# A change to a kernel

A Trainium2 kernel in raw Bass. Each change is traced through the code before it is run; then its result is given, and at the end why.

## The inputs

From the reference program:

~~~python
kernel_name = 'mk_gnn_preln_d2_gnn_r32_c0e4cc'
~~~

The reference program's inputs, by name, type and shape:

~~~text
x: float32 [3125, 256]
src: int32 [53125]
dst: int32 [53125]
edge_type_16: int32 [53125]
L0_gnn_U: float32 [4, 256, 16]
L0_gnn_Dmat: float32 [256, 256]
L0_gnn_head_w: float32 [4]
L1_gnn_relvectors: float32 [16, 256]
L1_gnn_w_ih: float32 [768, 256]
L1_gnn_w_hh: float32 [768, 256]
L1_gnn_b_ih: float32 [768]
L1_gnn_b_hh: float32 [768]
~~~

## The kernel

This version passes the check below. Parts that the changes do not touch are left out, as marked.

~~~python
import concourse.bass as bass
from concourse import mybir
from contextlib import ExitStack
FRONT = 192
PAD_NODE = 1 << 20
WINDOW = 125
TILES = 18
BIG = 1.0e30
HALO_EDGES = 128
def gnn_kernel(nc, x, edges, U, Dmat, head_w, rel, w_ih, w_hh, b_ih, b_hh, out):
    fp32, int32, bf16 = mybir.dt.float32, mybir.dt.int32, mybir.dt.bfloat16
    ALU, ACT = mybir.AluOpType, mybir.ActivationFunctionType
    AXX = mybir.AxisListType.X
    N, D = x.shape
    K, _, R = U.shape
    KR = K * R
    RELS = rel.shape[0]
    G3 = w_ih.shape[0]
    W, C = WINDOW, TILES
    NW = N // W
    SPAN = C * 128
    EP = edges.shape[1]
    E = EP - FRONT - SPAN - 256
    EF = E // W
    CH = D // 128
    HALO = 3 * HALO_EDGES + 2
    BLOCKS = -(-E // SPAN)
    CHUNKS = [(0, 8), (8, 16), (16, 18)]
    CHUNKS2 = [(0, 8), (8, 16), (16, 18)]
    PAIRS = NW // 2
    EPS, THRESH = 1e-5, 0.5 * 0.1
    assert N == NW * W and NW % 4 == 1 and BLOCKS <= NW and E == EF * W and C == CHUNKS[-1][1]
    ctx = ExitStack()
    with ctx:
        def sb(name, shape, dt=fp32):
            return ctx.enter_context(nc.sbuf_tensor(name, shape, dt))
        def sem(name):
            return ctx.enter_context(nc.semaphore(name))
        zu_table = nc.dram_tensor("zu_table", [N, KR], fp32, kind="Internal").ap()
        h2_table = nc.dram_tensor("h2_table", [N, D], fp32, kind="Internal").ap()
        logit_table = nc.dram_tensor("logit_table", [K, BLOCKS * SPAN], fp32, kind="Internal").ap()
        most_table = nc.dram_tensor("most_table", [N, K], fp32, kind="Internal").ap()
# ... lines 43 to 45 left out
        cnt_rows = sb("cnt_rows", [KR + RELS + 1, N])
        src_col = sb("src_col", [128, NW, C], int32)
        dst_col = sb("dst_col", [128, NW, C])
        kind_col = sb("kind_col", [128, NW, C])
# ... lines 50 to 60 left out
        UV = sb("UV", [KR, D])
        VV = sb("VV", [128, CH, D])
        shared = sb("shared", [128, 2 * C * D])
        SH = shared[:, :]
        def part(p, at, n, dt=fp32):
            v = SH[0:p, at:at + n]
            return v if dt == fp32 else v.bitcast(dt)
        rows_i = part(3 * C, 0, NW * 128, int32)
        rows_f = part(3 * C, NW * 128, NW * 128)
# ... lines 70 to 74 left out
        ohT = part(W, 2 * SPAN, SPAN // 2).bitcast(bf16)
        zs = [part(128, 3 * SPAN + h * C * KR, C * KR) for h in range(2)]
        assert 3 * SPAN + 2 * C * KR <= 2 * C * D
        any_dst_row, any_row, any_mask, any_masked = (part(W, n * SPAN, SPAN, dt) for n, dt in
# ... lines 79 to 81 left out
        any_near = part(128, 2 * BLOCKS * C, BLOCKS * C)
        hg = [part(128, h * C * D, C * D).rearrange("p (j d) -> p j d", j=C) for h in range(2)]
        setup = sb("setup", [128, 3536])
        def carve(region, p, sizes):
            at, views = 0, []
            for q, size in zip(p, sizes):
                n = size if isinstance(size, int) else size[0] * size[1]
                v = region[0:q, at:at + n]
                views.append(v if isinstance(size, int) else v.rearrange("p (a b) -> p a b", a=size[0]))
                at += n
            return views
# ... lines 93 to 95 left out
        SUMS = KR + K + RELS
        layer = sb("layer", [128, 3440])
        zu3 = sb("zu3", [W, 3, KR], bf16)
        rest = sb("rest", [W, 2, KR])
        prod, V, cut = carve(layer, (128, 128, K * C), (C * KR, (C, SUMS), (2, HALO)))
        cntT, h2T, redT, rz, nn, dd, outs = carve(layer, (KR + RELS + 1, 128, 128, W, W, W, W),
                                                  ((2, W), CH * W, CH * W, (2, 2 * D), D, D, (2, D)))
        cnt = sb("cnt", [W, NW])
# ... lines 104 to 133 left out
        most_e = sb("most_e", [128, C * K])
        sidx = sb("sidx", [128, 2, C], int32)
        L = sb("L", [128, C + 2, K])
        runs = sb("runs", [K * C, 2, 256])
# ... lines 138 to 147 left out
        banks = [ctx.enter_context(nc.psum_tensor(f"bank{i}", [128, 512], fp32)) for i in range(8)]
        def ps(i, p, a, b):
            return banks[i][0:p, a:b]
# ... lines 151 to 167 left out
        p_relw = sem("p_relw")
        g_zs = [[sem(f"g_zs{h}{c}") for c in range(3)] for h in range(2)]
        g_h = [[sem(f"g_h{h}{c}") for c in range(4)] for h in range(2)]
        c_pool = sem("c_pool")
        c_ident = sem("c_ident")
# ... lines 173 to 202 left out
        l_dense = sem("l_dense")
        hrow_made = sem("hrow_made")
        hrow_turned = sem("hrow_turned")
        hTw_kept = sem("hTw_kept")
        p_wT = sem("p_wT")
        a_wT = sem("a_wT")
        v_bias = sem("v_bias")
        oht_made = sem("oht_made")
        oh_made = sem("oh_made")
        zu3_made = sem("zu3_made")
        ohk_made = sem("ohk_made")
        cut_raw = sem("cut_raw")
        cut_made = sem("cut_made")
        zd_made = [sem(f"zd_made{c}") for c in range(3)]
        means_made = sem("means_made")
        turned_made = sem("turned_made")
        cnt_kept = sem("cnt_kept")
        prod_made = sem("prod_made")
        L_made = sem("L_made")
        LT_made = sem("LT_made")
        runs_made = sem("runs_made")
        segmax_made = sem("segmax_made")
        mT_made = sem("mT_made")
        dif_made = sem("dif_made")
        P_made = sem("P_made")
        V_made = sem("V_made")
        agg_made = sem("agg_made")
        den_made = sem("den_made")
        meansT_made = sem("meansT_made")
        grad_made = sem("grad_made")
        x1_made = sem("x1_made")
        stat_made = sem("stat_made")
        var_made = sem("var_made")
        ln_made = sem("ln_made")
        rsw_made = sem("rsw_made")
        h2_made = sem("h2_made")
        sidx_made = sem("sidx_made")
        oh2_made = sem("oh2_made")
        red_made = sem("red_made")
        red_kept = sem("red_kept")
        h2T_made = sem("h2T_made")
        h2T_kept = sem("h2T_kept")
        cntT_kept = sem("cntT_kept")
        gates_made = sem("gates_made")
        rz_made = sem("rz_made")
        nn_pre = sem("nn_pre")
        nn_made = sem("nn_made")
        mix = sem("mix")
        out_made = sem("out_made")
        any_in = sem("any_in")
        any_cast = sem("any_cast")
        any_zero = sem("any_zero")
        any_idx = sem("any_idx")
        any_g = sem("any_g")
        any_prod = sem("any_prod")
        any_L_made = sem("any_L_made")
        any_L_out = sem("any_L_out")
        l_any_dst = sem("l_any_dst")
        l_any_row = sem("l_any_row")
        any_masks = sem("any_masks")
        any_tops = sem("any_tops")
        any_most_made = sem("any_most_made")
        any_row_used = sem("any_row_used")
        any_most_out = sem("any_most_out")
        any_dif = sem("any_dif")
        any_P = sem("any_P")
        any_V = sem("any_V")
        any_ohk = sem("any_ohk")
        any_oh = sem("any_oh")
        any_agg_made = sem("any_agg_made")
        any_agg_kept = sem("any_agg_kept")
        any_red_made = sem("any_red_made")
        any_red_kept = sem("any_red_kept")
        CREDIT = 2
        FREE = 1
        SPLIT = 6
        GRP = 512 // (3 * C)
        GROUPS = [(a, min(a + GRP, NW)) for a in range(0, NW, GRP)]
        WC = G3 // 128
        block = ctx.enter_context(nc.Block())
        def flat(t3, t, n):
            f = t3.rearrange("p a b -> p (a b)") if len(t3.shape) == 3 else t3
            return f[:, bass.ds(t * n, n)]
        def windows(eng, body):
            with eng.Fori(0, PAIRS) as i:
                body(2 * i, i, 0)
                body(2 * i + 1, i, 1)
            body(NW - 1, PAIRS, 0)
        def load_rows(eng, a, b, loaded):
            with eng.Fori(a, b) as t:
                first = eng.value_load(starts[0:1, bass.ds(t, 1)], min_val=0, max_val=E)
                rows = edges[0, bass.ds(first + FRONT, SPAN)]
                eng.dma_start(rows_i[:, bass.ds(t * 128, 128)],
                              bass.AP(edges.tensor, rows.offset, [[EP, 3], [128, C], [1, 128]])).then_inc(loaded, 16)
        def overlapped(eng, step):
            step(0, 0, 0, True, False)
            with eng.Fori(0, PAIRS - 1) as i:
                step(2 * i + 1, i, 1, False, False)
                step(2 * i + 2, i + 1, 0, False, False)
            step(NW - 2, PAIRS - 1, 1, False, False)
            step(NW - 1, PAIRS, 0, False, True)
        def way(eng, windowed, by_blocks):
            eng.wait_ge(flag_ready, 1)
            eng.nop(nofuse=True)
            unsuited = eng.value_load(general[0:1, 0:1], min_val=0, max_val=1)
            with eng.If(unsuited < 1):
                windowed()
            with eng.Else():
                by_blocks()
        @block.sync
        def _(sp):
            for off, to, loaded in ((0, dcur, l_dst), (1, dnext, l_next), (HALO_EDGES + 1, dfar, l_next)):
                sp.dma_start(to, edges[1, FRONT + off:FRONT + off + E].rearrange("(p f) -> p f", p=W)).then_inc(loaded, 16)
            for i in range(5):
                a, b = i * NW // 5, (i + 1) * NW // 5
# ... lines 318 to 324 left out
            def load_window(t, h):
                first = sp.value_load(starts[0:1, bass.ds(t, 1)], min_val=0, max_val=E)
                one = edges[1, bass.ds(first + FRONT, SPAN)]
                sp.dma_start(dst_bc[h], bass.AP(edges.tensor, one.offset, [[0, W], [1, SPAN]])).then_inc(l_bc[h], 16)
                hal = edges[1, bass.ds(first + FRONT - 129, (C - 1) * 128 + HALO)]
                sp.dma_start(halo_i[:, h, :], bass.AP(edges.tensor, hal.offset,
                                                      [[128, C], [0, K], [1, HALO]])).then_inc(l_halo[h], 16)
            for i in range(5):
                a, b = i * NW // 5, (i + 1) * NW // 5
                sp.wait_ge(v_zu, b + CREDIT)
                sp.dma_start(zu_table[a * W:b * W, :].rearrange("(t p) d -> p t d", p=W), zus[:, a:b, :]).then_inc(st_zu, 16)
            def load_gru():
                sp.wait_ge(v_head, 6)
                for n, w in enumerate((w_ih, w_hh)):
                    sp.dma_start(wrow[:, n * WC:(n + 1) * WC, :], w.rearrange("(c p) d -> p c d", p=128)).then_inc(l_gru, 16)
                    sp.dma_start(brow[:, n, :], (b_ih, b_hh)[n].rearrange("(a d) -> a d", a=1)).then_inc(l_gru, 16)
                sp.dma_start(rels[:, :], rel).then_inc(l_gru, 16)
            def store_h2(t, h):
                sp.wait_ge(h2_made, t + 1)
                sp.dma_start(h2_table[bass.ds(t * W, W), :], h2s[:, h, :]).then_inc(st_h2, 16)
                sp.wait_ge(st_h2, 16 * (t + 1))
                sp.sem_inc(h2s_free, 1)
            def prefetch(t, h):
                sp.wait_ge(oht_made, t + 1)
                sp.wait_ge(cut_raw, t + 1)
                load_window(t + 2, h)
                store_h2(t, h)
            def load_h2(t, h):
                sp.dma_start(h2s[:, h, :], h2_table[bass.ds(t * W, W), :]).then_inc(l_h2[h], 16)
            def out_window(t, h):
                sp.wait_ge(out_made, t + 1)
                sp.dma_start(out[bass.ds(t * W, W), :], outs[:, h, :]).then_inc(st_out, 16)
                sp.wait_ge(st_out, 16 * (t + 1))
                sp.sem_inc(outs_free, 1)
            def turn(t, h):
                out_window(t, h)
                load_h2(t + 2, h)
            def place_relations():
                sp.wait_ge(v_bias, 3)
                sp.wait_ge(a_relw, 2)
                sp.dma_start(relw[KR:KR + RELS, :], relw_low[:, :]).then_inc(l_bias, 16)
                sp.dma_start(relw[KR + RELS:KR + RELS + 1, :], bfull[:, :]).then_inc(l_bias, 16)
            def second_layer():
                load_h2(0, 0)
                load_h2(1, 1)
                with sp.Fori(0, PAIRS - 1) as i:
                    turn(2 * i, 0)
                    turn(2 * i + 1, 1)
                turn(NW - 3, 0)
                out_window(NW - 2, 1)
                out_window(NW - 1, 0)
                sp.wait_ge(st_out, 16 * NW)
            def windowed():
                load_window(0, 0)
                load_window(1, 1)
                load_gru()
                with sp.Fori(0, PAIRS - 1) as i:
                    prefetch(2 * i, 0)
                    prefetch(2 * i + 1, 1)
                prefetch(NW - 3, 0)
                store_h2(NW - 2, 1)
                store_h2(NW - 1, 0)
                place_relations()
                second_layer()
            def by_blocks():
                load_gru()
                place_relations()
                for n, to in enumerate((src_col[:, 0:BLOCKS, :], any_dst_i, any_kind_i)):
                    sp.dma_start(to, edges[n, FRONT:FRONT + BLOCKS * SPAN].rearrange(
                        "(q p j) -> p q j", p=128, j=C)).then_inc(any_in, 16)
                with sp.Fori(0, BLOCKS) as q:
# ... lines 396 to 401 left out
                    one = edges[1, bass.ds(q * SPAN + FRONT, SPAN)]
                    sp.dma_start(any_dst_row, bass.AP(edges.tensor, one.offset, [[0, W], [1, SPAN]])).then_inc(l_any_dst, 16)
                    for k in range(K):
                        if k:
                            sp.wait_ge(any_row_used, q * K + k + FREE)
                        one = logit_table[k, bass.ds(q * SPAN, SPAN)]
                        sp.dma_start(any_row, bass.AP(logit_table.tensor, one.offset, [[0, W], [1, SPAN]])).then_inc(l_any_row, 16)
                sp.wait_ge(any_most_made, BLOCKS * K * NW + FREE)
                sp.dma_start(most_table.rearrange("(t p) k -> p t k", p=W), any_most[:, :, :]).then_inc(any_most_out, 16)
                with sp.Fori(0, PAIRS) as i:
                    store_h2(2 * i, 0)
                    store_h2(2 * i + 1, 1)
                store_h2(NW - 1, 0)
                second_layer()
            load_rows(sp, *GROUPS[2], l_rows[2])
            sp.wait_ge(a_col, 9)
            way(sp, windowed, by_blocks)
        @block.gpsimd
        def _(pool):
            nc.gpsimd.iota(win_first[:, :], pattern=[[W, NW]], base=0, channel_multiplier=0,
                           allow_small_or_imprecise_dtypes=True).then_inc(c_first, 1)
            nc.gpsimd.memset(ident[:, :], 0.0).then_inc(c_pool, 1)
            nc.gpsimd.iota(iota_w[:, :], pattern=[[1, 128]], base=0, channel_multiplier=0,
                           allow_small_or_imprecise_dtypes=True).then_inc(c_const, 1)
            nc.gpsimd.iota(iota_p[:, :], pattern=[[0, 1]], base=0, channel_multiplier=1,
                           allow_small_or_imprecise_dtypes=True).then_inc(c_const, 1)
            nc.gpsimd.iota(node_id[:, :], pattern=[[W, NW]], base=0, channel_multiplier=1,
                           allow_small_or_imprecise_dtypes=True).then_inc(c_const, 1)
            nc.gpsimd.memset(ones[:, :], 1.0).then_inc(c_const, 1)
            nc.gpsimd.memset(eps_col[:, :], EPS).then_inc(c_const, 1)
            nc.gpsimd.memset(cnt_rows[:, :], 1.0).then_inc(c_const, 1)
            nc.gpsimd.memset(relw_low[:, :], 0.0).then_inc(c_const, 1)
            nc.gpsimd.memset(L[:, :, :], -BIG).then_inc(c_const, 1)
            pool.wait_ge(c_pool, 1)
            nc.gpsimd.affine_select(out=ident[:, :], in_=ident[:, :], compare_op=ALU.not_equal, fill=1.0,
                                    base=0, pattern=[[-1, 128]], channel_multiplier=1).then_inc(c_ident, 1)
            def gather(t, i, h, table, to, width, done, layer):
                if layer == 0:
                    pool.wait_ge(V_made, t + 1)
                else:
                    pool.wait_ge(red_made, t + 1)
                pool.nop(nofuse=True)
                nc.gpsimd.tensor_copy(sidx[:, h, :], flat(src_col[:, :, :], t, C)).then_inc(sidx_made, 1)
                pool.wait_ge(sidx_made, layer * NW + t + 1)
                pool.nop(nofuse=True)
                for c, (a, b) in enumerate((CHUNKS, CHUNKS2)[layer]):
                    for j in range(a, b):
                        nc.gpsimd.indirect_dma_start(
                            out=to(h, j), out_offset=None, in_=table,
                            in_offset=bass.IndirectOffsetOnAxis(ap=sidx[:, h, j:j + 1], axis=0),
                        ).then_inc(done[h][c], 16)
            def windowed():
                pool.wait_ge(a_col, 1)
                pool.wait_ge(st_zu, 16 * 5)
                windows(pool, lambda t, i, h: gather(
                    t, i, h, zu_table, lambda h, j: zs[h][:, j * KR:(j + 1) * KR], KR, g_zs, 0))
                pool.wait_ge(st_h2, 16 * NW)
                windows(pool, lambda t, i, h: gather(
                    t, i, h, h2_table, lambda h, j: hg[h][:, j, :], D, g_h, 1))
            def block_gather(q, n, index, table, to):
                nc.gpsimd.tensor_copy(sidx[:, n % 2, :], index[:, bass.ds(q * C, C)]).then_inc(any_idx, 1)
                def rows():
                    for j in range(C):
                        nc.gpsimd.indirect_dma_start(
                            out=to(j), out_offset=None, in_=table,
                            in_offset=bass.IndirectOffsetOnAxis(ap=sidx[:, n % 2, j:j + 1], axis=0),
                        ).then_inc(any_g, 16)
                return rows
            def by_blocks():
                sources = src_col[:, :, :].rearrange("p q j -> p (q j)")
                pool.wait_ge(st_zu, 16 * 5)
                pool.wait_ge(any_in, 48)
                pool.wait_ge(any_cast, 4)
                with pool.Fori(0, BLOCKS) as q:
                    pool.wait_ge(any_L_made, q + FREE)
                    pool.nop(nofuse=True)
                    a = block_gather(q, 0, sources, zu_table, lambda j: zs[0][:, j * KR:(j + 1) * KR])
                    b = block_gather(q, 1, any_near_i, zu_table, lambda j: zs[1][:, j * KR:(j + 1) * KR])
                    pool.wait_ge(any_idx, 2 * q + 2)
                    pool.nop(nofuse=True)
                    a()
                    b()
                pool.wait_ge(any_most_out, 16)
                with pool.Fori(0, BLOCKS) as q:
                    pool.wait_ge(any_agg_made, q * NW + FREE)
                    pool.nop(nofuse=True)
                    a = block_gather(q, 0, sources, zu_table, lambda j: zs[0][:, j * KR:(j + 1) * KR])
                    b = block_gather(q, 1, any_near_i, most_table, lambda j: most_e[:, j * K:(j + 1) * K])
                    pool.wait_ge(any_idx, 2 * BLOCKS + 2 * q + 2)
                    pool.nop(nofuse=True)
                    a()
                    b()
                pool.wait_ge(st_h2, 16 * NW)
                with pool.Fori(0, BLOCKS) as q:
                    pool.wait_ge(any_red_made, q * NW + FREE)
                    pool.nop(nofuse=True)
                    a = block_gather(q, 0, sources, h2_table, lambda j: hg[0][:, j, :])
                    pool.wait_ge(any_idx, 4 * BLOCKS + q + 1)
                    pool.nop(nofuse=True)
                    a()
            pool.wait_ge(starts_ready, 1)
# ... lines 503 to 505 left out
        def _(dve):
            dve.sem_inc(V_made, CREDIT)
            dve.sem_inc(v_zu, CREDIT)
            dve.wait_ge(c_first, 1)
            nc.vector.tensor_scalar(half_below[:, :], win_first[0:W, :], -0.5, None, ALU.add).then_inc(v_half, 1)
# ... lines 511 to 538 left out
            def turn_h(t, h):
                dve.wait_ge(p_hT, t + 1 + CREDIT)
                nc.vector.tensor_copy(hTs[:, h, :], ps(h, 128, 0, CH * W)).then_inc(v_hT, 1)
            def project(t, h, ahead=True):
                if ahead:
                    turn_h(t + 1, 1 - h)
                dve.wait_ge(p_zub, t + 1)
                dve.nop(nofuse=True)
                nc.vector.tensor_copy(flat(zus[:, :, :], t, KR), ps(2 + h, W, 0, KR)).then_inc(v_zu, 1)
            turn_h(0, 0)
            with dve.Fori(0, PAIRS // 2) as i:
                for n in range(4):
                    project(4 * i + n, n % 2)
# ... lines 552 to 588 left out
            nc.vector.tensor_scalar(UV[:, :], ps(4, KR, 0, D), hst[:, 5:6], None, ALU.mult).then_inc(v_head, 1)
            def one_hots(t, h, layer):
                in0 = iota_w[:, 0:W].unsqueeze(1).broadcast_to([128, C, W])
                col = flat(dst_col[:, :, :], t, C).unsqueeze(2).broadcast_to([128, C, W])
                o = oh[:, h, :].rearrange("p (j w) -> p j w", j=C)
                nc.vector.scalar_tensor_tensor(o, in0, win_first[:, bass.ds(t, 1)], col, ALU.add,
                                               ALU.is_equal).then_inc((oh_made, oh2_made)[layer], 1)
            def target_one_hots(t, i, h):
                dve.wait_ge(l_bc[h], 16 * (i + 1))
                nc.vector.tensor_scalar(ohT, dst_bc[h], node_id[0:W, bass.ds(t, 1)], None, ALU.is_equal).then_inc(oht_made, 1)
            def split_rows(t):
                zt = flat(zus[:, :, :], t, KR)
                nc.vector.tensor_copy(zu3[:, 0, :], zt).then_inc(zu3_made, 1)
                dve.wait_ge(zu3_made, 5 * t + 1)
                nc.vector.tensor_tensor(rest[:, 0, :], zt, zu3[:, 0, :], ALU.subtract).then_inc(zu3_made, 1)
                dve.wait_ge(zu3_made, 5 * t + 2)
                nc.vector.tensor_copy(zu3[:, 1, :], rest[:, 0, :]).then_inc(zu3_made, 1)
                dve.wait_ge(zu3_made, 5 * t + 3)
                nc.vector.tensor_tensor(rest[:, 1, :], rest[:, 0, :], zu3[:, 1, :], ALU.subtract).then_inc(zu3_made, 1)
                dve.wait_ge(zu3_made, 5 * t + 4)
                nc.vector.tensor_copy(zu3[:, 2, :], rest[:, 1, :]).then_inc(zu3_made, 1)
            def find_cuts(i, h):
                dve.wait_ge(l_halo[h], 16 * (i + 1))
                nc.vector.tensor_tensor(cut[:, h, 1:HALO], halo_i[:, h, 1:HALO], halo_i[:, h, 0:HALO - 1],
                                        ALU.not_equal).then_inc(cut_raw, 1)
            def relation_one_hots(t):
                kc = flat(kind_col[:, :, :], t, C).unsqueeze(2).broadcast_to([128, C, RELS])
                io = iota_w[:, 0:RELS].unsqueeze(1).broadcast_to([128, C, RELS])
                nc.vector.tensor_tensor(V[:, :, KR + K:SUMS], io, kc, ALU.is_equal).then_inc(ohk_made, 1)
            def logits(t, i, h, c):
                a, b = CHUNKS[c]
                dve.wait_ge(g_zs[h][c], 16 * (b - a) * (i + 1))
                dve.wait_ge(zd_made[c], t + 1)
                nc.vector.tensor_tensor(prod[:, a * KR:b * KR], zs[h][:, a * KR:b * KR], ps(c, 128, 0, (b - a) * KR),
                                        ALU.mult).then_inc(prod_made, 1)
                dve.wait_ge(prod_made, 3 * t + c + 1)
                nc.vector.tensor_reduce(L[:, 1 + a:1 + b, :],
                                        prod[:, a * KR:b * KR].rearrange("p (j k r) -> p j k r", k=K, r=R),
                                        AXX, ALU.add).then_inc(L_made, 1)
            def biases():
                dve.wait_ge(l_gru, 16 * 5)
                nc.vector.tensor_tensor(bfull[:, 0:2 * D], brow[:, 0, 0:2 * D], brow[:, 1, 0:2 * D], ALU.add).then_inc(v_bias, 1)
                nc.vector.tensor_copy(bfull[:, 2 * D:3 * D], brow[:, 0, 2 * D:3 * D]).then_inc(v_bias, 1)
                nc.vector.tensor_copy(bfull[:, 3 * D:4 * D], brow[:, 1, 2 * D:3 * D]).then_inc(v_bias, 1)
            def attend(t, i, h, first, last):
                logits(t, i, h, 0)
                if not first:
                    renew(t - 1)
                logits(t, i, h, 1)
                if not first:
                    shift(t - 1)
                logits(t, i, h, 2)
                dve.wait_ge(LT_made, t + 1)
                dve.wait_ge(cut_made, t + 1)
                nc.vector.tensor_tensor_scan(runs[:, 0, :], cutf[:, h, 1:2 * HALO_EDGES + 1], ps(3, K * C, 0, 256), -BIG,
                                             ALU.add, ALU.max).then_inc(runs_made, 1)
                nc.vector.tensor_tensor_scan(runs[:, 1, ::-1], cutf[:, h, HALO_EDGES + 2:HALO][:, ::-1],
                                             ps(3, K * C, 128, 384)[:, ::-1],
                                             -BIG, ALU.add, ALU.max).then_inc(runs_made, 1)
                dve.wait_ge(runs_made, 2 * t + 2)
                nc.vector.tensor_tensor(segmax[:, :], runs[:, 0, 128:256], runs[:, 1, 0:128], ALU.max).then_inc(segmax_made, 1)
                ahead = (t + 1, i + h, 1 - h)
                if not last:
                    target_one_hots(*ahead)
                dve.wait_ge(mT_made, t + 1)
                nc.vector.tensor_tensor(dif[:, :], L[:, 1:C + 1, :].rearrange("p j k -> p (j k)"),
                                        ps(4, 128, 0, K * C), ALU.subtract).then_inc(dif_made, 1)
                if not last:
                    split_rows(t + 1)
                dve.wait_ge(P_made, t + 1)
                nc.vector.tensor_tensor(V[:, :, 0:KR].rearrange("p j (k r) -> p j k r", k=K),
                                        zs[h].rearrange("p (j k r) -> p j k r", k=K, r=R),
                                        V[:, :, KR:KR + K].unsqueeze(3).broadcast_to([128, C, K, R]),
                                        ALU.mult).then_inc(V_made, 1)
                if not last:
                    find_cuts(i + h, 1 - h)
                    one_hots(t + 1, 1 - h, 0)
                else:
                    biases()
                dve.wait_ge(agg_made, t + 1)
                weigh(t, ps(5, W, 0, SUMS))
                if not last:
                    relation_one_hots(t + 1)
                keep_means(t)
            def weigh(t, sums):
                nc.vector.tensor_scalar(den[:, 0, :], sums[:, KR:KR + K], 1e-16, None, ALU.add).then_inc(den_made, 1)
                dve.wait_ge(den_made, 2 * t + 1)
                nc.vector.reciprocal(den[:, 1, :], den[:, 0, :]).then_inc(den_made, 1)
                dve.wait_ge(den_made, 2 * t + 2)
                nc.vector.tensor_tensor(means[:, 0:KR].rearrange("p (k r) -> p k r", k=K),
                                        sums[:, 0:KR].rearrange("p (k r) -> p k r", k=K),
                                        den[:, 1, :].unsqueeze(2).broadcast_to([W, K, R]), ALU.mult).then_inc(means_made, 1)
                nc.vector.tensor_copy(means[:, KR:KR + RELS], sums[:, KR + K:SUMS]).then_inc(means_made, 1)
            def keep_means(t):
                dve.wait_ge(turned_made, t + 1)
                dve.wait_ge(cnt_kept, t + 1)
                nc.vector.tensor_copy(meansT[:, :], ps(4, KR + RELS, 0, W)).then_inc(meansT_made, 1)
            def renew(t):
                dve.wait_ge(grad_made, t + 1)
                nc.vector.tensor_scalar(tmp[:, :], ps(6, W, 0, D), THRESH, 0.0, ALU.subtract, ALU.max).then_inc(x1_made, 1)
                dve.wait_ge(x1_made, 2 * t + 1)
                xt = flat(xs[:, :, :], t, D)
                nc.vector.tensor_tensor(xt, xt, tmp[:, :], ALU.add).then_inc(x1_made, 1)
                dve.wait_ge(x1_made, 2 * t + 2)
                dve.nop(nofuse=True)
                nc.vector.bn_stats(stat[:, :], xt).then_inc(stat_made, 1)
                dve.wait_ge(stat_made, t + 1)
                dve.nop(nofuse=True)
                nc.vector.bn_aggr(mvw[:, :], stat[:, :]).then_inc(var_made, 1)
            def shift(t):
                dve.wait_ge(ln_made, 2 * t + 2)
                nc.vector.scalar_tensor_tensor(rsw[:, 2:3], mvw[:, 0:1], -1.0, rsw[:, 1:2], ALU.mult, ALU.mult).then_inc(rsw_made, 1)
            def gru(t, i, h, ahead):
                if ahead:
                    dve.wait_ge(red_made, t + CREDIT)
                    one_hots(t + 1, 1 - h, 1)
                mix_gates(t, h)
            def mix_gates(t, h):
                gate = (5, 3)[h]
                dve.wait_ge(rz_made, t + 1)
                nc.vector.tensor_tensor(nn[:, :], rz[:, h, 0:D], ps(gate, W, D, 2 * D), ALU.mult).then_inc(nn_pre, 1)
                dve.wait_ge(nn_pre, 2 * t + 1)
                nc.vector.tensor_tensor(nn[:, :], nn[:, :], ps(gate, W, 0, D), ALU.add).then_inc(nn_pre, 1)
                dve.wait_ge(nn_made, t + 1)
                nc.vector.tensor_tensor(dd[:, :], h2s[:, h, :], nn[:, :], ALU.subtract).then_inc(mix, 1)
                dve.wait_ge(mix, 3 * t + 1)
                nc.vector.tensor_tensor(dd[:, :], dd[:, :], rz[:, h, D:2 * D], ALU.mult).then_inc(mix, 1)
                dve.wait_ge(mix, 3 * t + 2)
                nc.vector.tensor_tensor(dd[:, :], dd[:, :], nn[:, :], ALU.add).then_inc(mix, 1)
                dve.wait_ge(mix, 3 * t + 3)
                dve.wait_ge(outs_free, t + 1)
                nc.vector.tensor_tensor(outs[:, h, :], dd[:, :], flat(xs[:, :, :], t, D), ALU.add).then_inc(out_made, 1)
            def windowed():
                target_one_hots(0, 0, 0)
                split_rows(0)
                find_cuts(0, 0)
                one_hots(0, 0, 0)
                relation_one_hots(0)
                overlapped(dve, attend)
                renew(NW - 1)
                shift(NW - 1)
                one_hots(0, 0, 1)
                with dve.Fori(0, PAIRS) as i:
                    gru(2 * i, i, 0, True)
                    gru(2 * i + 1, i, 1, True)
                gru(NW - 1, PAIRS, 0, False)
            def block_one_hots(q, t):
                in0 = iota_w[:, 0:W].unsqueeze(1).broadcast_to([128, C, W])
                col = flat(dst_col[:, :, :], q, C).unsqueeze(2).broadcast_to([128, C, W])
                nc.vector.scalar_tensor_tensor(oh[:, 0, :].rearrange("p (j w) -> p j w", j=C), in0,
                                               win_first[:, bass.ds(t, 1)], col, ALU.add, ALU.is_equal).then_inc(any_oh, 1)
            def by_blocks():
# ... lines 741 to 754 left out
                with dve.Fori(0, BLOCKS) as q:
                    dve.wait_ge(any_g, 16 * 2 * C * (q + 1))
                    nc.vector.tensor_tensor(prod[:, :], zs[0], zs[1], ALU.mult).then_inc(any_prod, 1)
                    dve.wait_ge(any_prod, q + 1)
                    nc.vector.tensor_reduce(any_L[:, bass.ds(q * K * C, K * C)].rearrange("p (k j) -> p j k", k=K),
# ... lines 760 to 762 left out
                with dve.Fori(0, BLOCKS) as q:
                    dve.wait_ge(l_any_dst, 16 * (q + 1))
                    for k in range(K):
                        dve.wait_ge(l_any_row, 16 * (q * K + k + 1))
                        dve.nop(nofuse=True)
                        with dve.Fori(0, NW) as t:
                            n = (q * K + k) * NW + t
# ... lines 770 to 777 left out
                            dve.wait_ge(any_most_made, n + FREE)
                            dve.nop(nofuse=True)
                            most = any_most[:, :, :].rearrange("p t k -> p (t k)")[:, bass.ds(t * K + k, 1)]
                            nc.vector.tensor_tensor(most, most, any_top[:, :], ALU.max).then_inc(any_most_made, 1)
                        dve.sem_inc(any_row_used, 1)
                with dve.Fori(0, BLOCKS) as q:
                    dve.wait_ge(any_g, 16 * 2 * C * (q + 1 + BLOCKS))
                    dve.nop(nofuse=True)
                    nc.vector.tensor_tensor(dif[:, :].rearrange("p (k j) -> p k j", k=K),
                                            any_L[:, bass.ds(q * K * C, K * C)].rearrange("p (k j) -> p k j", k=K),
# ... lines 788 to 791 left out
                    nc.vector.tensor_tensor(V[:, :, 0:KR].rearrange("p j (k r) -> p j k r", k=K),
                                            zs[0].rearrange("p (j k r) -> p j k r", k=K, r=R),
                                            V[:, :, KR:KR + K].unsqueeze(3).broadcast_to([128, C, K, R]),
                                            ALU.mult).then_inc(any_V, 1)
                    kc = flat(kind_col[:, :, :], q, C).unsqueeze(2).broadcast_to([128, C, RELS])
                    io = iota_w[:, 0:RELS].unsqueeze(1).broadcast_to([128, C, RELS])
                    nc.vector.tensor_tensor(V[:, :, KR + K:SUMS], io, kc, ALU.is_equal).then_inc(any_ohk, 1)
                    dve.nop(nofuse=True)
                    with dve.Fori(0, NW) as t:
                        n = q * NW + t
                        dve.wait_ge(any_agg_made, n + FREE)
                        dve.nop(nofuse=True)
                        block_one_hots(q, t)
                        dve.wait_ge(any_agg_made, n + 1 + FREE)
                        dve.wait_ge(any_agg_kept, n + FREE)
                        dve.nop(nofuse=True)
                        a = any_agg[:, bass.ds(t * SUMS, SUMS)]
                        nc.vector.tensor_tensor(a, a, ps(5, W, 0, SUMS), ALU.add).then_inc(any_agg_kept, 1)
                dve.wait_ge(any_agg_kept, BLOCKS * NW + FREE)
                def finish(t, i, h):
                    weigh(t, any_agg[:, bass.ds(t * SUMS, SUMS)])
                    keep_means(t)
                    renew(t)
                    shift(t)
# ... lines 816 to 820 left out
                with dve.Fori(0, BLOCKS) as q:
                    dve.nop(nofuse=True)
                    with dve.Fori(0, NW) as t:
                        n = q * NW + t
                        dve.wait_ge(any_red_made, n + FREE)
                        dve.nop(nofuse=True)
                        block_one_hots(q, t)
                        dve.wait_ge(any_red_made, n + 1 + FREE)
                        dve.wait_ge(any_red_kept, CH * n + FREE)
                        dve.nop(nofuse=True)
                        for c in range(CH):
                            a = any_red[:, bass.ds(t * W + c * N, W)]
                            nc.vector.tensor_tensor(a, a, ps(c, 128, 0, W), ALU.add).then_inc(any_red_kept, 1)
                windows(dve, lambda t, i, h: mix_gates(t, h))
            dve.sem_inc(outs_free, CREDIT)
            dve.wait_ge(c_const, 8)
            dve.wait_ge(a_col, 9)
            way(dve, windowed, by_blocks)
        @block.scalar
        def _(act):
# ... lines 841 to 859 left out
            def normalise(t, h):
                act.wait_ge(p_hT, t + 1)
                act.nop(nofuse=True)
                nc.scalar.activation(hn[:, h, :], flat(xs[:, :, :], t, D), ACT.Relu, bias=nmr[:, bass.ds(t, 1)],
                                     scale=rstd[:, bass.ds(t, 1)]).then_inc(a_hn, 1)
            with act.Fori(0, PAIRS // 2) as i:
                for n in range(4):
                    normalise(4 * i + n, n % 2)
            normalise(NW - 1, 0)
            def keep_columns(g):
                a, b = GROUPS[g]
                act.wait_ge(p_col, g + 1)
                v = ps(5 + g, 128, 0, (b - a) * 3 * C).rearrange("p (t n j) -> p t n j", n=3, j=C)
                for n, to in enumerate((src_col, dst_col, kind_col)):
                    nc.scalar.activation(to[:, a:b, :], v[:, :, n, :], ACT.Copy).then_inc(a_col, 1)
            a, b = GROUPS[0]
            act.wait_ge(l_rows[0], 16 * b)
# ... lines 877 to 883 left out
            def keep_weights(groups=range(8)):
                for g in groups:
                    n, c, half = g // 4, g // 2 % 2, g % 2
                    act.wait_ge(p_wT, g + 1)
                    to = (wihT, whhT)[n]
                    nc.scalar.activation(to[:, c, half * G3 // 2:(half + 1) * G3 // 2], ps((7, 3)[g % 2], 128, 0, G3 // 2),
                                         ACT.Copy).then_inc(a_wT, 1)
            def keep_relations():
                act.wait_ge(p_relT, 1)
                nc.scalar.activation(relT[:, :], ps(5, 128, 0, CH * RELS), ACT.Copy).then_inc(a_relT, 1)
                act.wait_ge(p_relw, 1)
                nc.scalar.activation(relw_low[:, 0:2 * D], ps(7, RELS, 0, 2 * D), ACT.Copy).then_inc(a_relw, 1)
                nc.scalar.activation(relw_low[:, 2 * D:3 * D], ps(4, RELS, 0, D), ACT.Copy).then_inc(a_relw, 1)
            act.sem_inc(h2s_free, CREDIT)
            act.sem_inc(cnt_kept, 1)
            def cuts(t, h):
                act.wait_ge(cut_raw, t + 1)
                nc.scalar.activation(cutf[:, h, 1:HALO], cut[:, h, 1:HALO], ACT.Copy, scale=-BIG).then_inc(cut_made, 1)
            def attend(t, i, h, first, last):
                if last:
                    keep_weights(range(0, 2))
                if not first:
                    normalise_rows(t - 1, 1 - h)
                keep_turned(t)
                act.wait_ge(dif_made, t + 1)
                nc.scalar.activation(V[:, :, KR:KR + K], dif[:, :].rearrange("p (j k) -> p j k", k=K), ACT.Exp,
                                     scale=float(R) ** -0.5).then_inc(P_made, 1)
                if not last:
                    cuts(t + 1, 1 - h)
                else:
                    keep_weights(range(2, 8))
                keep_counts(t)
                if not last:
                    dense_row(t + 1)
            def dense_row(t):
                if not (isinstance(t, int) and t == 0):
                    act.wait_ge(hrow_turned, t)
                    act.nop(nofuse=True)
                nc.scalar.activation(hrow, flat(xs[:, :, :], t, D), ACT.Relu, bias=nmr[:, bass.ds(t, 1)],
                                     scale=rstd[:, bass.ds(t, 1)]).then_inc(hrow_made, 1)
            def keep_turned(t):
                act.wait_ge(hrow_turned, t + 1)
                nc.scalar.activation(hTw, ps(5, 128, 0, CH * W), ACT.Copy).then_inc(hTw_kept, 1)
            def keep_counts(t):
                act.wait_ge(meansT_made, t + 1)
                act.nop(nofuse=True)
                nc.scalar.activation(cnt_rows[KR:KR + RELS, bass.ds(t * W, W)], meansT[KR:KR + RELS, :],
                                     ACT.Copy).then_inc(cnt_kept, 1)
            def normalise_rows(t, h):
                act.wait_ge(var_made, t + 1)
                nc.scalar.activation(rsw[:, 0:1], mvw[:, 1:2], ACT.Ln, bias=eps_col[0:W, :]).then_inc(ln_made, 1)
                act.wait_ge(ln_made, 2 * t + 1)
                nc.scalar.activation(rsw[:, 1:2], rsw[:, 0:1], ACT.Exp, scale=-0.5).then_inc(ln_made, 1)
                act.wait_ge(h2s_free, t + 1)
                act.wait_ge(rsw_made, t + 1)
                act.nop(nofuse=True)
                nc.scalar.activation(h2s[:, h, :], flat(xs[:, :, :], t, D), ACT.Relu, bias=rsw[:, 2:3],
                                     scale=rsw[:, 1:2]).then_inc(h2_made, 1)
            def gru(t, i, h):
                update(t, h, [ps(c, 128, 0, W) for c in range(CH)])
            def update(t, h, sums):
                nc.scalar.activation(cntT[KR:, h, :], cnt_rows[KR:, bass.ds(t * W, W)], ACT.Copy).then_inc(cntT_kept, 1)
                act.wait_ge(h2T_made, t + 1)
                nc.scalar.activation(h2T[:, :], ps(6, 128, 0, CH * W), ACT.Copy).then_inc(h2T_kept, 1)
                act.wait_ge(red_made, t + 1 + CREDIT)
                act.nop(nofuse=True)
                for c in range(CH):
                    nc.scalar.activation(redT[:, c * W:(c + 1) * W], sums[c], ACT.Copy).then_inc(red_kept, 1)
                act.wait_ge(gates_made, t + 1)
                nc.scalar.activation(rz[:, h, :], ps((4, 2)[h], W, 0, 2 * D), ACT.Sigmoid).then_inc(rz_made, 1)
                act.wait_ge(nn_pre, 2 * t + 2)
                nc.scalar.activation(nn[:, :], nn[:, :], ACT.Tanh).then_inc(nn_made, 1)
            def windowed():
                cuts(0, 0)
                dense_row(0)
                overlapped(act, attend)
                normalise_rows(NW - 1, 0)
                keep_relations()
                act.wait_ge(cnt_kept, NW + 1)
                windows(act, gru)
# ... lines 964 to 971 left out
                def finish(t, i, h):
                    keep_turned(t)
                    keep_counts(t)
                    normalise_rows(t, h)
# ... lines 976 to 987 left out
        def _(pe):
# ... lines 989 to 1004 left out
            def turn_h(t, h):
                pe.wait_ge(a_hn, t + 1)
                for c in range(CH):
                    last = tr(ps(h, 128, c * W, (c + 1) * W), hn[:, h, c * 128:(c + 1) * 128], ident[0:W, 0:W])
                last.then_inc(p_hT, 1)
            def project(t, h, ahead=True):
                if ahead:
                    turn_h(t + 1, 1 - h)
                pe.wait_ge(v_hT, t + 1)
                pe.wait_ge(v_zu, t + 1)
                for c in range(CH):
                    last = mm(ps(2 + h, W, 0, KR), hTs[:, h, c * W:(c + 1) * W], Us[:, c, :],
                              start=c == 0, stop=c == CH - 1)
                last.then_inc(p_zub, 1)
# ... lines 1019 to 1023 left out
            def turn_rows_of_edges(g):
                a, b = GROUPS[g]
                for t in range(a, b):
                    last = tr(ps(5 + g, 128, (t - a) * 3 * C, (t - a + 1) * 3 * C), rows_f[:, t * 128:(t + 1) * 128],
                              ident[0:3 * C, 0:3 * C])
                last.then_inc(p_col, 1)
            pe.wait_ge(a_rowf, 1)
            pe.wait_ge(v_chk, 4)
            turn_rows_of_edges(0)
            pe.wait_ge(v_zu, NW + CREDIT)
            pe.wait_ge(v_gd, 1)
            for a in range(CH):
# ... lines 1036 to 1046 left out
            def turn_weights(groups=range(8)):
                pe.wait_ge(l_gru, 16 * 5)
                for g in groups:
                    n, c, half = g // 4, g // 2 % 2, g % 2
                    if g >= 2:
                        pe.wait_ge(a_wT, g - 1)
                    for m in range(WC // 2):
                        last = tr(ps((7, 3)[g % 2], 128, m * 128, (m + 1) * 128),
                                  wrow[:, n * WC + half * WC // 2 + m, c * 128:(c + 1) * 128], ident[:, :])
                    last.then_inc(p_wT, 1)
            def relation_products():
                for c in range(CH):
                    last = tr(ps(5, 128, c * RELS, (c + 1) * RELS), rels[:, c * 128:(c + 1) * 128], ident[0:RELS, 0:RELS])
                last.then_inc(p_relT, 1)
                pe.wait_ge(a_relT, 1)
                pe.wait_ge(a_wT, 8)
                for b, lo, hi in ((7, 0, 2 * D), (4, 2 * D, 3 * D)):
                    for c in range(CH):
                        last = mm(ps(b, RELS, 0, hi - lo), relT[:, c * RELS:(c + 1) * RELS], wihT[:, c, lo:hi],
                                  start=c == 0, stop=c == CH - 1)
                last.then_inc(p_relw, 1)
                pe.wait_ge(a_relw, 2)
            def target_rows(t):
                pe.wait_ge(oht_made, t + 1)
                pe.wait_ge(zu3_made, 5 * t + 5)
                for c, (a, b) in enumerate(CHUNKS):
                    for j in range(a, b):
                        for m in range(3):
                            last = mm(ps(c, 128, (j - a) * KR, (j - a + 1) * KR), ohT[:, j * 128:(j + 1) * 128],
                                      zu3[:, m, :], start=m == 0, stop=m == 2)
                    last.then_inc(zd_made[c], 1)
            def attend(t, h, ahead):
# ... lines 1079 to 1094 left out
                pe.wait_ge(ohk_made, t + 1)
                pe.wait_ge(V_made, t + 1 + CREDIT)
                for j in range(C):
                    last = mm(ps(5, W, 0, SUMS), oh[:, h, j * W:(j + 1) * W], V[:, j, :], start=j == 0, stop=j == C - 1)
                last.then_inc(agg_made, 1)
                step_rows(t)
            def turn_row(t):
                pe.wait_ge(hrow_made, t + 1)
                for c in range(CH):
                    last = tr(ps(5, 128, c * W, (c + 1) * W), hrow[:, c * 128:(c + 1) * 128], ident[0:W, 0:W])
                last.then_inc(hrow_turned, 1)
            def dense_part(t):
                pe.wait_ge(hTw_kept, t + 1)
                for c in range(CH):
                    mm(ps(6, W, 0, D), hTw[:, c * W:(c + 1) * W], VV[:, c, :], start=c == 0, stop=False)
            def step_rows(t):
                pe.wait_ge(means_made, 2 * t + 2)
                tr(ps(4, KR + RELS, 0, W), means[:, :], ident[0:W, 0:W]).then_inc(turned_made, 1)
                pe.wait_ge(meansT_made, t + 1)
                mm(ps(6, W, 0, D), meansT[0:KR, :], UV[:, :], start=False, stop=True).then_inc(grad_made, 1)
            pe.sem_inc(red_made, CREDIT)
            def gru(t, i, h):
                own_first = isinstance(t, int)
                turn_rows(t, i, h)
                pe.wait_ge(oh2_made, t + 1)
                for q, (a, b) in enumerate(CHUNKS2):
                    if q == (0 if own_first else 1):
                        own_gates(t, h)
                    pe.wait_ge(g_h[h][q], 16 * (b - a) * (i + 1))
                    for j in range(a, b):
                        for c in range(CH):
                            last = mm(ps(c, 128, 0, W), hg[h][:, j, c * 128:(c + 1) * 128], oh[:, h, j * W:(j + 1) * W],
                                      start=j == 0, stop=j == C - 1)
                last.then_inc(red_made, 1)
                gates(t, h)
            def turn_rows(t, i, h):
                pe.wait_ge(l_h2[h], 16 * (i + 1))
                for c in range(CH):
                    last = tr(ps(6, 128, c * W, (c + 1) * W), h2s[:, h, c * 128:(c + 1) * 128], ident[0:W, 0:W])
                last.then_inc(h2T_made, 1)
            def own_gates(t, h):
                rzb, nb = ((4, 5), (2, 3))[h]
                pe.wait_ge(cntT_kept, t + 1)
                mm(ps(rzb, W, 0, 2 * D), cntT[KR:, h, :], relw[KR:, 0:2 * D], start=True, stop=False)
                mm(ps(nb, W, 0, 2 * D), cntT[KR:, h, :], relw[KR:, 2 * D:4 * D], start=True, stop=False)
                pe.wait_ge(h2T_kept, t + 1)
                for c in range(CH):
                    mm(ps(rzb, W, 0, 2 * D), h2T[:, c * W:(c + 1) * W], whhT[:, c, 0:2 * D], start=False, stop=False)
                    mm(ps(nb, W, D, 2 * D), h2T[:, c * W:(c + 1) * W], whhT[:, c, 2 * D:3 * D], start=False, stop=False)
            def gates(t, h):
                rzb, nb = ((4, 5), (2, 3))[h]
                pe.wait_ge(red_kept, 2 * t + 2)
                for c in range(CH):
                    mm(ps(rzb, W, 0, 2 * D), redT[:, c * W:(c + 1) * W], wihT[:, c, 0:2 * D], start=False, stop=c == CH - 1)
                    last = mm(ps(nb, W, 0, D), redT[:, c * W:(c + 1) * W], wihT[:, c, 2 * D:3 * D], start=False, stop=c == CH - 1)
                last.then_inc(gates_made, 1)
            def windowed():
                target_rows(0)
                with pe.Fori(0, PAIRS) as i:
                    attend(2 * i, 0, True)
                    attend(2 * i + 1, 1, True)
                attend(NW - 1, 0, False)
                relation_products()
                pe.wait_ge(l_bias, 32)
                windows(pe, gru)
            def block_gru(t, i, h):
                turn_rows(t, i, h)
                own_gates(t, h)
                pe.sem_inc(red_made, 1)
                gates(t, h)
# ... lines 1165 to 1181 left out
                def finish(t, i, h):
                    turn_row(t)
                    dense_part(t)
                    step_rows(t)
# ... lines 1186 to 1202 left out
def kernel(**inputs):
# ... lines 1204 to 1212 left out
    for name, before, after in (("src", 0, 0), ("dst", -1, PAD_NODE), ("edge_type_16", 0, 0)):
# ... lines 1214 to 1216 left out
    for name in names:
        a = _np.stack(rows) if name == "edges" else _np.ascontiguousarray(inputs[name])
        arrays[f"in_{name}"] = a
        args.append(nc.dram_tensor(f"in_{name}", a.shape, _mybir.dt.from_np(a.dtype), kind="ExternalInput").ap())
    shape = inputs["x"].shape
    args.append(nc.dram_tensor("out_dram", shape, _mybir.dt.float32, kind="ExternalOutput").ap())
# ... lines 1223 to 1225 left out
~~~

## The check

Each version is built for the chip and then run in the instruction-level simulator with its race detector on. The run must end, and the outputs must be finite and agree with the reference within bounds. A version can fail by a data race, a semaphore race, a deadlock, NaN or inf, wrong values, a read of memory that it has not written, or a refusal by the build. The simulator fills memory that was never written with NaN and refuses most reads of bytes that still belong to an earlier tile.

## Change 1, to the kernel above

~~~diff
--- before.py
+++ after.py
@@ -236,7 +236,7 @@
         ln_made = sem("ln_made")
         rsw_made = sem("rsw_made")
         h2_made = sem("h2_made")
-        sidx_made = sem("sidx_made")
+        sidx_made = [sem(f"sidx_made{h}") for h in range(2)]
         oh2_made = sem("oh2_made")
         red_made = sem("red_made")
         red_kept = sem("red_kept")
@@ -435,14 +435,8 @@
             pool.wait_ge(c_pool, 1)
             nc.gpsimd.affine_select(out=ident[:, :], in_=ident[:, :], compare_op=ALU.not_equal, fill=1.0,
                                     base=0, pattern=[[-1, 128]], channel_multiplier=1).then_inc(c_ident, 1)
-            def gather(t, i, h, table, to, width, done, layer):
-                if layer == 0:
-                    pool.wait_ge(V_made, t + 1)
-                else:
-                    pool.wait_ge(red_made, t + 1)
-                pool.nop(nofuse=True)
-                nc.gpsimd.tensor_copy(sidx[:, h, :], flat(src_col[:, :, :], t, C)).then_inc(sidx_made, 1)
-                pool.wait_ge(sidx_made, layer * NW + t + 1)
+            def gather(i, h, table, to, done, layer):
+                pool.wait_ge(sidx_made[h], layer * (PAIRS + 1 - h) + i + 1)
                 pool.nop(nofuse=True)
                 for c, (a, b) in enumerate((CHUNKS, CHUNKS2)[layer]):
                     for j in range(a, b):
@@ -452,12 +446,14 @@
                         ).then_inc(done[h][c], 16)
             def windowed():
                 pool.wait_ge(a_col, 1)
+                for h in range(2):
+                    nc.gpsimd.tensor_copy(sidx[:, h, :], src_col[:, h, :]).then_inc(sidx_made[h], 1)
                 pool.wait_ge(st_zu, 16 * 5)
                 windows(pool, lambda t, i, h: gather(
-                    t, i, h, zu_table, lambda h, j: zs[h][:, j * KR:(j + 1) * KR], KR, g_zs, 0))
+                    i, h, zu_table, lambda h, j: zs[h][:, j * KR:(j + 1) * KR], g_zs, 0))
                 pool.wait_ge(st_h2, 16 * NW)
                 windows(pool, lambda t, i, h: gather(
-                    t, i, h, h2_table, lambda h, j: hg[h][:, j, :], D, g_h, 1))
+                    i, h, h2_table, lambda h, j: hg[h][:, j, :], g_h, 1))
             def block_gather(q, n, index, table, to):
                 nc.gpsimd.tensor_copy(sidx[:, n % 2, :], index[:, bass.ds(q * C, C)]).then_inc(any_idx, 1)
                 def rows():
@@ -625,6 +621,9 @@
                 nc.vector.tensor_reduce(L[:, 1 + a:1 + b, :],
                                         prod[:, a * KR:b * KR].rearrange("p (j k r) -> p j k r", k=K, r=R),
                                         AXX, ALU.add).then_inc(L_made, 1)
+            def sources(t, h):
+                dve.nop(nofuse=True)
+                nc.vector.tensor_copy(sidx[:, h, :], flat(src_col[:, :, :], t, C)).then_inc(sidx_made[h], 1)
             def biases():
                 dve.wait_ge(l_gru, 16 * 5)
                 nc.vector.tensor_tensor(bfull[:, 0:2 * D], brow[:, 0, 0:2 * D], brow[:, 1, 0:2 * D], ALU.add).then_inc(v_bias, 1)
@@ -660,6 +659,12 @@
                                         zs[h].rearrange("p (j k r) -> p j k r", k=K, r=R),
                                         V[:, :, KR:KR + K].unsqueeze(3).broadcast_to([128, C, K, R]),
                                         ALU.mult).then_inc(V_made, 1)
+                if last:
+                    dve.wait_ge(V_made, NW + CREDIT)
+                    sources(0, 0)
+                elif not (isinstance(t, int) and t == NW - 2):
+                    dve.wait_ge(V_made, t + 1 + CREDIT)
+                    sources(t + 2, h)
                 if not last:
                     find_cuts(i + h, 1 - h)
                     one_hots(t + 1, 1 - h, 0)
@@ -701,6 +706,7 @@
             def gru(t, i, h, ahead):
                 if ahead:
                     dve.wait_ge(red_made, t + CREDIT)
+                    sources(t + 1, 1 - h)
                     one_hots(t + 1, 1 - h, 1)
                 mix_gates(t, h)
             def mix_gates(t, h):
~~~

### Trace

**Step 1. The hunks.**
- Semaphores: `sidx_made` becomes a list of two, `sidx_made0` and `sidx_made1`.
- Pool `gather`: loses its waits on `V_made` and `red_made` and its copy into `sidx`. It keeps one wait, on `sidx_made[h]` at `layer * (PAIRS + 1 - h) + i + 1`.
- Pool `windowed`: copies `src_col[:, 0, :]` and `src_col[:, 1, :]` into the two `sidx` slots after `a_col` 1. The `gather` calls lose `t` and the width.
- DVE: a new `sources(t, h)` copies window t's indices into `sidx[:, h, :]`.
- DVE `attend`: after `V_made`, a self-wait and `sources(t + 2, h)`; for the last window `sources(0, 0)`; nothing for NW-2.
- DVE `gru`: `sources(t + 1, 1 - h)` between the `red_made` wait and `one_hots`.

**Step 2. Does each window get exactly one index copy in layer 0?** `overlapped` runs t=0, then pairs (2i+1, 2i+2) for i up to PAIRS-2, then NW-2, then NW-1. With NW = 2·PAIRS+1 the loop ends on t = 2·PAIRS-2 = NW-3.
- t=0 makes window 2 in slot 0. t=1 makes window 3 in slot 1.
- The loop's last odd t is 2·PAIRS-3 = NW-4, making NW-2 in slot 1. Its last even t is NW-3, making NW-1 in slot 0.
- NW-2 is passed as a Python int, so the `isinstance` test skips it. Loop indices are not ints, and their branch is always the copying one.

Windows 0 and 1 come from the Pool. Slot 0 receives 0, 2, ..., NW-1, which is PAIRS+1 increments. Slot 1 receives 1, 3, ..., NW-2, which is PAIRS. The largest index read is NW-1, in bounds.

**Step 3. Do the Pool's thresholds match?** In layer 0, window 2i+h waits for i+1: window 0 for 1, window 2 for 2, window NW-1 for PAIRS+1. All equal the count at that copy. In layer 1 the base is PAIRS+1 for slot 0 and PAIRS for slot 1. `sources(0, 0)` raises slot 0 to PAIRS+2, and window 0 waits for PAIRS+1+0+1 = PAIRS+2. `gru(0)` makes window 1, raising slot 1 to PAIRS+1, its threshold. The final `gru(NW-1, PAIRS, 0, False)` copies nothing, while `gru(NW-2)` made NW-1: slot 0 ends at 2·PAIRS+2, and the wait is PAIRS+1+PAIRS+1, the same number. The counts agree.

**Step 4. Can DVE overwrite `sidx` in layer 0 while a gather reads it?** `sources(t + 2, h)` overwrites the indices of window t. Earlier in the same `attend`, each `logits` waits `g_zs[h][c]` at `16 * (b - a) * (i + 1)`, for all three chunks. This is the full count of every indirect DMA issued for that slot so far: 128, 128 and 32 for window 0. The Trainium skill's DMA page says that only the full increment means that all data has landed. Several DMAs share one semaphore, which that page warns of, but the wait asks for the total of all issued, and none for window t+2 can be in flight yet. So every reader of the slot has finished. The Pool's initial copy into the slot is ordered too: copy, `sidx_made[h]`, Pool wait, DMAs, `g_zs`, DVE.

**Step 5. Did the removed `V_made` wait protect `zs`?** Previously gather t waited for `V_made` t+1, which with CREDIT 2 means that V of window t-2 was complete. Now gather t+2 waits for the copy that DVE issued after `dve.wait_ge(V_made, t + 1 + CREDIT)`. V_made is 2 at the start and t+3 after window t. For t=0 the wait is 3, met only by window 0's V. The other reader, the `prod` multiply, completed at `prod_made`. The line is a DVE self-wait, so that V is complete before the copy is issued. Windows 0 and 1 have no predecessor in `zs`; their old waits were met by the credit alone, so they carried no order over setup readers of `shared`. The `st_zu` wait stays before them.

**Step 6. Are the values in `src_col` there?** The Pool copies windows 0 and 1 after `a_col` 1. GROUPS[0] covers 512//54 = 9 windows, and its `src_col` activation is the first of the three in `keep_columns(0)`, so both lie in it. The order of the calls to `keep_columns` is partly in left-out lines. The Pool read these same two windows under this same wait before. DVE reads all later windows after `dve.wait_ge(a_col, 9)`, which completes all three groups. No writer of `src_col` follows in the windowed branch; its reload by DMA is in the other branch.

**Step 7. Layer 1, slot reuse.** `sources(0, 0)` comes after `V_made` NW+2 and after the three `g_zs[0]` waits at i=PAIRS, so window NW-1's gathers are finished. `sources(1, 1)` in `gru(0)` follows `red_made` 2, which is only the credit. Is slot 1 then free? Its last readers are the gathers of NW-2, whose counts DVE awaited in `logits(NW-2)`. They are complete. `sources(2, 0)` follows `red_made` 3, the real completion of window 0. PE issued that group after waiting `g_h[0][q]` for each q at full count, so both the index reads and the writes to `hg[0]` are over. In general `gru(t)` waits t+2, meaning windows 0 to t-1 are reduced, and it overwrites indices of window t-1.

**Step 8. `hg` reuse without the Pool's `red_made` wait.** Gather t needs PE to be done with window t-2. Its index copy is issued in `gru(t-1)` after `red_made` t+1, exactly the old threshold. The first gathers overlay `zs`, `ohT` and `dst_bc`, and `pool.wait_ge(st_h2, 16 * NW)` remains ahead of them. The last `h2` depends on `rsw_made` of NW-1, behind all attention work.

**Step 9. A cycle?** In layer 0, logits(t) needs gather t, which needs the copy made in attend(t-2): always earlier on DVE. In layer 1, PE window t needs `oh2_made` t+1 and gather t. Both come from DVE's `gru(t-1)`, before its `mix_gates`, and need only PE's window t-2. `gru(0)` starts on the credit. At the layer boundary DVE makes `sources(0, 0)` without waiting for the Pool's next layer. No cycle appears.

**Step 10. Semaphore race?** Each `sidx_made[h]` has two incrementing engines, but the Pool's single increment precedes DVE's first through the chain of step 4. DVE's next increment on a slot depends on gathers issued after the previous wait was passed, so no wait can be met by a different increment. The printed block path uses `any_idx`; its left-out lines cannot be checked.

**Step 11. Legality and values.** The DVE copy is int32 to int32 in SBUF, [128, 18] on both sides. DVE computes in fp32, exact below 2^24. The column copies already pass these node indices through ScalarE's fp32, and no source padding exceeds node range. The copy has a single SBUF input at partition 0, so the two-input hang condition cannot arise from it. In a 2-port mode it may block GpSimd, which costs time only. It adds one more semaphore, and the total cannot be formed. `dve.nop(nofuse=True)` stands before the dynamic slice as elsewhere.

**Step 12. Forecast.** No fault was found. The riskiest new access is DVE's overwrite of `sidx[:, h, :]` while SWDGE gathers may still read it. It is closed by the `g_zs[h][c]` waits in `logits` for layer 0 and by `dve.wait_ge(red_made, t + CREDIT)` in layer 1. The remaining doubt lies in left-out lines. The version is expected to pass.

Verdict before the run: it passes the check (chance of passing: 94 in 100).

### Result

The version passed the check.

## Why change 1 passed

A near version failed with a semaphore race:

~~~text
SemaphoreRace: DVE (I-1671) increments semaphore 211:sidx_made from 2 to 3 and is not ordered after Pool (I-721)'s wait for it >= 2, which can be met by Pool (I-651) (incremented it to 2) and also by this update: on hardware the wait may pass after either.
~~~

From that version to this one:

~~~diff
--- before.py
+++ after.py
@@ -237,5 +237,5 @@
         rsw_made = sem("rsw_made")
         h2_made = sem("h2_made")
-        sidx_made = sem("sidx_made")
+        sidx_made = [sem(f"sidx_made{h}") for h in range(2)]
         oh2_made = sem("oh2_made")
         red_made = sem("red_made")
@@ -436,6 +436,6 @@
             nc.gpsimd.affine_select(out=ident[:, :], in_=ident[:, :], compare_op=ALU.not_equal, fill=1.0,
                                     base=0, pattern=[[-1, 128]], channel_multiplier=1).then_inc(c_ident, 1)
-            def gather(t, h, table, to, done, layer):
-                pool.wait_ge(sidx_made, layer * NW + t + 1)
+            def gather(i, h, table, to, done, layer):
+                pool.wait_ge(sidx_made[h], layer * (PAIRS + 1 - h) + i + 1)
                 pool.nop(nofuse=True)
                 for c, (a, b) in enumerate((CHUNKS, CHUNKS2)[layer]):
@@ -448,11 +448,11 @@
                 pool.wait_ge(a_col, 1)
                 for h in range(2):
-                    nc.gpsimd.tensor_copy(sidx[:, h, :], src_col[:, h, :]).then_inc(sidx_made, 1)
+                    nc.gpsimd.tensor_copy(sidx[:, h, :], src_col[:, h, :]).then_inc(sidx_made[h], 1)
                 pool.wait_ge(st_zu, 16 * 5)
                 windows(pool, lambda t, i, h: gather(
-                    t, h, zu_table, lambda h, j: zs[h][:, j * KR:(j + 1) * KR], g_zs, 0))
+                    i, h, zu_table, lambda h, j: zs[h][:, j * KR:(j + 1) * KR], g_zs, 0))
                 pool.wait_ge(st_h2, 16 * NW)
                 windows(pool, lambda t, i, h: gather(
-                    t, h, h2_table, lambda h, j: hg[h][:, j, :], g_h, 1))
+                    i, h, h2_table, lambda h, j: hg[h][:, j, :], g_h, 1))
             def block_gather(q, n, index, table, to):
                 nc.gpsimd.tensor_copy(sidx[:, n % 2, :], index[:, bass.ds(q * C, C)]).then_inc(any_idx, 1)
@@ -624,5 +624,5 @@
             def sources(t, h):
                 dve.nop(nofuse=True)
-                nc.vector.tensor_copy(sidx[:, h, :], flat(src_col[:, :, :], t, C)).then_inc(sidx_made, 1)
+                nc.vector.tensor_copy(sidx[:, h, :], flat(src_col[:, :, :], t, C)).then_inc(sidx_made[h], 1)
             def biases():
                 dve.wait_ge(l_gru, 16 * 5)
~~~

The easiest break is the index handover, since Pool makes the copies for windows 0 and 1 and DVE makes the later ones.

In the near version both engines raised one `sidx_made`. The message has Pool's I-651 take it to 2, Pool's I-721 wait for 2, and DVE's I-1671 raise it to 3 unordered after that wait. I-721 is likely window 1's gather, whose threshold there is 0 + 1 + 1 = 2, and I-1671 likely `sources(2, 0)`. Of Pool's gathers, DVE has by then waited only for window 0's, at `g_zs[0][c]`; its other printed waits before that copy name no step of Pool's window 1. Nothing shows that Pool has passed window 1's wait, nor that I-651, which that wait counted, is complete, since window 0's wait was only for 1. The rule behind the message: an update that could also meet a wait must be ordered after it or after the increments that it counted.

Now window 1 waits for `sidx_made[1]` at 1, and DVE's copy for window 2 raises only `sidx_made[0]`. DVE first raises `sidx_made[1]` in `attend(1)`, after `dve.wait_ge(g_zs[h][c], 16 * (b - a) * (i + 1))` for slot 1. Those gathers are issued after Pool's wait. The same line shows that the slot's readers are finished: the skill's DMA page takes the full count as landed. In layer 1, `dve.wait_ge(red_made, t + CREDIT)` gives that order from window 2 on. The first copy into each slot there rests on the last `g_zs` waits.

The trace in hindsight. Step 10 decides the case: each slot's next increment depends on gathers issued after the previous wait on that slot. Steps 4 and 7 supply the chains. Step 3's counts recompute: slot 0 gets PAIRS+1 increments in layer 0, then 1 and PAIRS more, giving 2·PAIRS+2, the last threshold. The trace did not name the shared-counter hazard that the split removes. The order of the `keep_columns` calls (step 6) and the block path's hidden lines (step 10) rested on left-out code. The pass settles the former for the simulated path; whether the block path was taken is not shown. The chip was not run.

To carry over. When index copies for alternating slots move to a second engine, check that each increment is ordered after every earlier wait on the same semaphore that it could meet, or after the increments that the wait counted. A completion wait on one slot's gathers does not order the other slot's wait that Pool issues after them, so a counter per slot is what makes that chain sufficient here.
